# A change to a kernel

A Trainium2 kernel in raw Bass. Each change is traced through the code before it is run; then its result is given, and at the end why.

## The inputs

From the reference program:

~~~python
kernel_name = 'mk_sandwich_d1_jaxref_r8_d82a95'
~~~

The reference program's inputs, by name, type and shape:

~~~text
L0_attn_hidden_states: float32 [2, 1024, 128]
L0_attn_w_q: float32 [128, 128]
L0_attn_w_k: float32 [128, 128]
L0_attn_w_v: float32 [128, 128]
L0_attn_w_b: float32 [128, 4]
L0_attn_conv_q_w: float32 [128, 4]
L0_attn_conv_k_w: float32 [128, 4]
L0_attn_conv_v_w: float32 [128, 4]
L0_attn_fir1: float32 [128, 1]
L0_attn_fir3: float32 [128, 3]
L0_attn_fir7: float32 [128, 7]
L0_attn_fir15: float32 [128, 15]
L0_attn_fir31: float32 [128, 31]
L0_attn_gate_w1: float32 [156, 256]
L0_attn_gate_b1: float32 [256]
L0_attn_gate_w2: float32 [256, 28]
L0_attn_gate_b2: float32 [28]
L0_attn_norm_w: float32 [32]
L0_attn_w_o: float32 [128, 128]
L0_ffn_Wg: float32 [16, 128]
L0_ffn_W1: float32 [16, 128, 128]
L0_ffn_W2: float32 [16, 64, 128]
L0_ffn_Ws1: float32 [128, 256]
L0_ffn_Ws2: float32 [128, 128]
~~~

## The kernel

This version passes the check below. Parts that the changes do not touch are left out, as marked.

~~~python
import concourse.bass as bass
from concourse import mybir
from contextlib import ExitStack
import numpy as np
NB, SEQ, D = 2, 1024, 128
H, DH, C = 4, 32, 32
TILES = 4
TB = SEQ // TILES
TT = NB * TB
NCH = TB // C
G = NB * NCH
A = 4
# ... lines 13 to 18 left out
E, HE, HS = 16, 64, 128
PAIRS = E // 2
# ... lines 21 to 30 left out
C_END = C_SEL + PAIRS * 128
def shape_constants():
# ... lines 33 to 45 left out
    for t in range(PAIRS):
# ... lines 47 to 67 left out
def build(nc, x_dram, w_q, w_k, w_v, w_b, conv_q, conv_k, conv_v, fir1,
# ... lines 69 to 72 left out
    with ctx:
        def sb(name, shape, dt=f32):
            return ctx.enter_context(nc.sbuf_tensor(name, shape, dt))
# ... lines 76 to 82 left out
        headsel = sb("headsel", [32, 2 * A, 128])
        selb = sb("selb", [48, PAIRS, 128], bf16)
        identb = sb("identb", [128, 128], bf16)
        ffn = sb("ffn", [128, 6, TT])
        sg, sc, hT = ffn[:, 0:2, :], ffn[:, 2:4, :], ffn[:, 4:6, :]
        wraw = sb("wraw", [128, 3, 128])
        convw = sb("convw", [128, 3, 4])
        pr = sb("pr", [128, 3, NB, 3 + TB])
        wb_raw = sb("wb_raw", [128, H])
        wb_rep = sb("wb_rep", [128, H, 32])
        toep0 = sb("toep0", [128, NG, 128])
        toep1 = sb("toep1", [128, NG, 64])
        toep2 = sb("toep2", [64, H, 64])
        zeros = sb("zeros", [128, A, HALO * NB])
        fir1_row = sb("fir1_row", [128, 128])
        g1x = sb("g1x", [128, 2 * D])
        g1s = sb("g1s", [NS * H, 2 * D])
        gb1 = sb("gb1", [128, 2])
        g2raw = sb("g2raw", [128, 2, NS * H])
        g2 = sb("g2", [128, 2, NS, H])
        gb2raw = sb("gb2raw", [128, NS * H])
        gb2 = sb("gb2", [128, NS, H])
        normw = sb("normw", [128, 1])
        wo_raw = sb("wo_raw", [128, 128])
        wo = sb("wo", [128, 128])
        wg_raw = sb("wg_raw", [E, 128])
        wgT = sb("wgT", [128, E])
        w1 = sb("w1", [128, PAIRS, 2, 2, HE])
        w2 = sb("w2", [128, PAIRS, 128])
        ws1 = sb("ws1", [128, 2 * HS])
        ws2 = sb("ws2", [128, 128])
        one = sb("one", [128, 1])
        x_all = sb("x_all", [128, TILES, A, 128])
        st = sb("st", [128, (TILES - 1) * A, 6])
        mvx = sb("mvx", [128, (TILES - 1) * A, 2])
        mv1 = sb("mv1", [128, A, 2])
        rs = sb("rs", [128, 4, 2 * A * H])
        rnT = sb("rnT", [2 * A * H, 128])
        aspare = sb("aspare", [128, 96])
        xrs = sb("xrs", [128, 2, TILES * A])
# ... lines 123 to 128 stand in the diff
        xnT = [sb(f"xnT{i}", [128, NB, TB]) for i in range(3)]
        XV = sb("XV", [128, G, 2, C])
        XV = [XV, ffn[:, 0:2, :].rearrange("p u (g w i) -> p (u g) w i", w=2, i=C)]
        kqs = [XV[0].rearrange("p g w i -> p (g w i)").rearrange("p (i n) -> p i n", i=2), ffn[:, 0:2, :]]
        vF = sb("vF", [128, TT])
        vP = [sb(f"vP{i}", [128, TT]) for i in range(2)]
        sq = [sb("sq", [128, 2, TT]), ffn[:, 2:4, :]]
        kq = [sb(f"kq{i}", [128, G, 2, C]) for i in range(2)]
        beta = [sb("beta", [128, TT]), ffn[:, 4, :]]
        betaB = [sb("betaB", [128, G, C]), ffn[:, 5, :].rearrange("p (g i) -> p g i", g=G)]
        v16 = sb("v16", [128, NG, 8 + Q, NB])
        v2 = sb("v2", [64, H, Q, NB])
        vB = [sb(f"vB{i}", [128, G, C]) for i in range(2)]
        E_ = [b[:, 0, :].rearrange("p (g i) -> p g i", g=G) for b in sq]
        tmpB = [b[:, 1, :].rearrange("p (g i) -> p g i", g=G) for b in sq]
        XT = [sb(f"XT{i}", [128, G, C]) for i in range(2)]
        kB = [sb(f"kB{i}", [128, G, C]) for i in range(2)]
        attnT = [sb(f"attnT{i}", [128, G, C]) for i in range(2)]
        S = sb("S", [128, 2, NB, DH])
        r = sb("r", [128, NB, DH])
        u = sb("u", [128, NB, DH])
        oF = sb("oF", [128, TT])
        SM = [sb(f"SM{i}", [128, NS, A, H, DH]) for i in range(2)]
        sel = SM[1][0:48, 0:2, :, :, :].rearrange("e s a h c -> e (s a h c)")
        stat = sb("stat", [128, A, NS, H])
        hid = sb("hid", [128, 2, TT])
        z = sb("z", [128, A, NS * H])
        za = sb("za", [128, A, NS * H])
        ze = sb("ze", [128, A, NS * H])
        zl = sb("zl", [128, A, NS * H])
        wt = sb("wt", [128, NS, A, H])
        wsum = sb("wsum", [128, A, H])
        prod = hid[:, 0, :].rearrange("p (a h c) -> p a h c", a=A, h=H)
        acc = hid[:, 1, :].rearrange("p (a h c) -> p a h c", a=A, h=H)
        ss = sb("ss", [128, A, H])
        oT = sb("oT", [128, TT])
        x2n = sb("x2n", [128, A, 128])
        statT = x2n[0:NS * H, :, :].rearrange("s a n -> s (a n)")
        x2T = [sb(f"x2T{i}", [128, TT]) for i in range(2)]
        rl = sb("rl", [128, A, E])
# ... lines 169 to 176 left out
        cwT = sb("cwT", [48, TT], bf16)
# ... lines 178 to 188 left out
        def bank(i, n=1):
            return PS[:, 512 * i:512 * (i + n)]
# ... lines 191 to 203 left out
        signals = """
            xn_ready     x normalised (DVE)
            xnT_ps       ... transposed, in PSUM
            xnT_ready    x feature-major in SBUF
            proj_ps      v, then k, then q projected, in PSUM
            halo         the last 3 tokens of the tile before are in front of these
            proj_out     v, k, q projected, in SBUF
            v_conv       v convolved
            kq_conv      k, then q: the same
            beta_ps      beta's logits, in PSUM
            kq_silu      silu of k, then of q
            sq_done      their squares
            silu_done    v feature-major
            vb_done      ... token by token within its chunks (DVE)
            vP_done      v in the column order of the token-major streams
            beta_exp     tanh(beta's logits / 2), then beta
            v_spilt      v in DRAM, phase by phase (zeros in front of the first tile too)
            v16_in       ... back in SBUF, as the FIRs' matmuls read it
            ssq_ps       sums of squares per head and token
            rn_ready     inverse norms (DVE)
            rnT_ps       ... transposed, in PSUM
            rnT_ready    ... in SBUF
            rnF_ps       ... a row for each feature, in PSUM
            kq_ready     k and q normalised, k transposed
            gram_ps      k.k and k.q of half the chunks
            e_ready      a half of I + the next level's part of X L, transposed: 2 at the start, then 2 a level
            m_ps         that matrix times the transposes of X and of X L, in PSUM
            xv_ready     X and X L in SBUF, a half of a level
            T_ready      a half of (T diag(beta))^T
            ks_ps        K S of a chunk
            r_ready      v - K S
            u_ps         u = T diag(beta) r, in PSUM
            u_ready      ... in SBUF
            ds_ps        K^T u
            s_ready      the state after a chunk (1 for the zero state)
            o_ps         all outputs of a tile's scan
            fir_ps       a head's four FIRs, in PSUM
            fir_out      ... in the streams' buffer
            vt_ps        v token-major, in PSUM
            vt_out       ... in the streams' buffer
            dt_ps        the scan's result token-major, in PSUM
            dt_out       ... in the streams' buffer
            mix_in       the one-tap stream (Pool)
            xr_ready     1 / sigma of x's rows and -mean / sigma (DVE)
            x1r_ready    the same of x1
            mix_o        the streams mixed
            mix_sq       ... squared
            y_sq         the sums of squares of the rows of the attention's output
            yo_sq        the same of the experts' output
            wcentre      the output weights centred
            oF_ready     the scan's result feature-major in SBUF
            stat_part    six of the streams' mean absolute values
            stat_ready   the streams' mean absolute values
            statT_ps     ... transposed, in PSUM
            statT_ready  ... in SBUF
            hidx_ps      the gate's first layer, x's part
            hid_ps       a half of the gate's first layer
            hid_ready    ... after gelu
            logit_ps     the gate's logits, in PSUM
            z_ready      ... with the bias
            zabs         |z|
            z_exp        exp(-|z|)
            z_ln         ln(1 + exp(-|z|))
            wt_ready     the streams' weights
            mixed        the streams mixed and normalised
            oT_ps        ... transposed, in PSUM
            oT_ready     ... in SBUF
            y_ps         the attention's output
            x2_ready     the experts' input
            x2T_ps       ... transposed, in PSUM
            x2T_ready    ... in SBUF
            router_ps    the router's logits
            re_in        ... less their maximum
            re_out       ... exponentials
            cw_ready     the experts' weights, in three parts
            cwT_ps       ... transposed, in PSUM
            cwT_ready    ... in SBUF
            gate_ps      an expert's gate
            wts_ps       a pair's weights, a row for each hidden unit
            up_ps        an expert's up projection
# ... lines 284 to 290 stand in the diff
        s = {line.split()[0]: sem(line.split()[0]) for line in signals.strip().splitlines()}
        stage_one = "proj_ps proj_out v_conv kq_conv beta_ps kq_silu sq_done silu_done vb_done vP_done beta_exp ssq_ps rn_ready rnT_ps rnT_ready rnF_ps kq_ready gram_ps e_ready m_ps xv_ready T_ready"
        s1 = {name: sem(name + "_1") for name in stage_one.split()}
        def on(k, name):
            return s1[name] if k == 1 else s[name]
        def nth(k):
            return (0, 0, 1, 2)[k]
        block = ctx.enter_context(nc.Block())
        x_v = x_dram.rearrange("b (t q a) d -> b q t (a d)", t=TILES, a=A)
        o_v = out.rearrange("b (t q a) d -> b q t (a d)", t=TILES, a=A)
        proj = [(convw[:, i, :], w) for i, w in ((2, conv_v), (1, conv_k), (0, conv_q))]
        early = [
            (wb_raw[:, :], w_b), (wg_raw[:, :], Wg),
            (headsel[:, :, :], consts[0:32, C_HEAD:C_SEL].rearrange("p (t n) -> p t n", n=128)),
        ]
        late = [
            (fir1_row[:, :], fir1.rearrange("c k -> (c k)").partition_broadcast(128)),
            (g1x[:, :], gate_w1[0:D, :]),
            (gb1[:, :], gate_b1.rearrange("(a p) -> p a", p=128)),
            (g2raw[:, :, :], gate_w2.rearrange("(a p) n -> p a n", p=128)),
            (gb2raw[:, :], gate_b2.partition_broadcast(128)),
            (wo_raw[:, :], w_o), (sel, consts[0:48, C_SEL:C_END]),
            (w2[:, :, :], W2.rearrange("(t e) h d -> (e h) t d", e=2)),
            (ws1[:, :], Ws1), (ws2[:, :], Ws2),
        ]
        late += [(g1s[4 * i:4 * i + 4, :], gate_w1[D + 4 * STREAM[i]:D + 4 * STREAM[i] + 4, :]) for i in range(NS)]
        late += [(normw[32 * h:32 * h + 32, :], norm_w.rearrange("(c a) -> c a", a=1)) for h in range(H)]
        late += [(w1[:, :, i, e, :], W1.rearrange("(t e) d (i h) -> i e d t h", e=2, i=2)[i, e]) for i in range(2) for e in range(2)]
        W_PROJ, W_IN, W_LATE = 16 * (len(proj) + 3), 16 * len(early), 16 * len(late)
        V16_IN = 6
        @block.gpsimd
        def _(eng):
            eng.memset(S[:, :, :, :], 0.0).then_inc(s["s_ready"], 1)
            eng.memset(pr[:, :, :, 0:3], 0.0).then_inc(init, 1)
            eng.memset(zeros[:, :, :], 0.0).then_inc(init, 1)
            eng.memset(one[:, :], 1.0).then_inc(init, 1)
            eng.memset(cw3[:, :, :, :], 0.0).then_inc(init, 1)
            eng.wait_ge(w_late, W_LATE)
            def fir1_stream(k):
                eng.wait_ge(s["vt_out"], k + 1)
# ... lines 331 to 377 left out
        @block.scalar
        def _(eng):
            for t in range(TILES):
                for b in range(NB):
                    eng.dma_start(x_all[b:128:2, t, :, :],
                                  x_v[b, :, t, :]).then_inc(x_in if t else x0_in, 16)
                if t == 0:
                    for i, w in ((2, w_v), (1, w_k), (0, w_q)):
                        eng.dma_start(wraw[:, i, :], w).then_inc(w_proj, 16)
            eng.wait_ge(init, 4)
            spare = [0]
            def tables_of(function):
                c = spare[0]
                spare[0] += 1
                eng.activation(aspare[:, c:c + 1], one[:, :], function)
            tables_of(ACT.Silu)
            def tokens_to_features(k):
                if k > 2:
                    eng.wait_ge(s["hidx_ps"], k - 2)
                eng.wait_ge(s["xnT_ps"], k + 1)
                eng.activation(xnT[k % 3][:, :, :].rearrange("p b (q a) -> p a q b", a=A),
                               bank(bank1(k, 0)).rearrange("p (a q b) -> p a q b", a=A, b=NB), ACT.Copy).then_inc(s["xnT_ready"], 1)
            def x_norm(k):
                eng.wait_ge(s["xr_ready"], k + 1)
                if k > 0:
                    eng.wait_ge(s["xnT_ps"], k)
                for a in range(A):
                    t = eng.activation(xn[:, a, :], x_all[:, k, a, :], ACT.Identity, bias=xrs[:, 1, A * k + a:A * k + a + 1],
                                       scale=xrs[:, 0, A * k + a:A * k + a + 1])
                t.then_inc(s["xn_ready"], 1)
            def mix_square(k):
                eng.wait_ge(s["mix_o"], k + 1)
                eng.activation(prod, acc, ACT.Square).then_inc(s["mix_sq"], 1)
            def y_squares(k):
                eng.wait_ge(s["y_ps"], k + 1)
                for a in range(A):
                    t = eng.activation(ysq[:, 0, a, :], bank(6)[:, 128 * a:128 * a + 128], ACT.Square, accum_out=yss[:, a:a + 1])
                t.then_inc(s["y_sq"], 1)
            def x1_norm(k):
                eng.wait_ge(s["x1r_ready"], k + 1)
# ... lines 418 to 425 stand in the diff
            def scan_out(k):
                eng.wait_ge(s["o_ps"], k + 1)
                eng.activation(oF[:, :].rearrange("p (a q b) -> p b q a", a=A, b=NB),
                               bank(3).rearrange("p (b q a) -> p b q a", a=A, b=NB), ACT.Copy).then_inc(s["oF_ready"], 1)
            def projected(k, i):
                if k > 0:
                    eng.wait_ge(on(k - 1, "v_conv" if i == 2 else "kq_conv"), (nth(k - 1) + 1) * (1 if i == 2 else 2) - (i == 1))
                    eng.activation(pr[:, i, :, 0:3], pr[:, i, :, TB:TB + 3], ACT.Copy).then_inc(s["halo"], 1)
                    eng.wait_ge(s["halo"], 3 * k - i)
                eng.wait_ge(on(k, "proj_ps"), 3 * nth(k) + 3 - i)
                eng.activation(pr[:, i, :, 3:3 + TB], bank(bank1(k, {2: 1, 1: 0, 0: 1}[i])).rearrange("p (b n) -> p b n", b=NB),
                               ACT.Copy).then_inc(on(k, "proj_out"), 1)
            def values(k):
                eng.wait_ge(on(k, "v_conv"), nth(k) + 1)
                eng.activation(vF[:, :], vF[:, :], ACT.Silu).then_inc(on(k, "silu_done"), 1)
            def values_by_phase(k):
                if k > 1:
                    eng.wait_ge(s["vt_ps"], k - 1)
                    eng.wait_ge(s["v_spilt"], 16 * k)
                eng.wait_ge(on(k, "silu_done"), nth(k) + 1)
                eng.activation(vP[k % 2][:, :].rearrange("p (a q b) -> p b q a", a=A, b=NB),
                               vF[:, :].rearrange("p (b q a) -> p b q a", a=A, b=NB), ACT.Copy).then_inc(on(k, "vP_done"), 1)
            def silu_and_square(k, i):
                eng.wait_ge(on(k, "kq_conv"), 2 * nth(k) + i + 1)
                eng.activation(kqs[k == 1][:, i, :], kqs[k == 1][:, i, :], ACT.Silu).then_inc(on(k, "kq_silu"), 1)
                eng.wait_ge(on(k, "kq_silu"), 2 * nth(k) + i + 1)
                eng.activation(sq[k == 1][:, i, :], kqs[k == 1][:, i, :], ACT.Square).then_inc(on(k, "sq_done"), 1)
            def betas(k):
                eng.wait_ge(on(k, "beta_ps"), nth(k) + 1)
                eng.activation(beta[k == 1][:, :], bank(bank1(k, 0)), ACT.Tanh, scale=0.5).then_inc(on(k, "beta_exp"), 1)
                eng.wait_ge(on(k, "beta_exp"), 2 * nth(k) + 1)
                eng.activation(beta[k == 1][:, :], beta[k == 1][:, :], ACT.Copy, bias=0.5, scale=0.5).then_inc(on(k, "beta_exp"), 1)
            def norms_back(k):
                eng.wait_ge(on(k, "rnT_ps"), nth(k) + 1)
                if k > 0:
                    eng.wait_ge(on(k - 1, "rnF_ps"), nth(k - 1) + 1)
                eng.activation(rnT[:, :], bank(bank1(k, 0))[0:2 * A * H, 256:384], ACT.Copy).then_inc(on(k, "rnT_ready"), 1)
            def levels_out(k, i):
                f = i % 2
                w = slice(0 if i > 1 else 1, 2)
                eng.wait_ge(on(k, "m_ps"), 10 * nth(k) + i + 1)
                eng.activation(XV[k == 1][:, 8 * f:8 * f + 8, w, :], bank(bank1(k, f)).rearrange("p (g w i) -> p g w i", g=8, w=2)[:, :, w, :],
                               ACT.Copy).then_inc(on(k, "xv_ready"), 1)
            def scan_u(k, n):
                eng.wait_ge(s["u_ps"], NCH * k + n + 1)
                eng.activation(u[:, :, :], bank(0)[:, 64:128].rearrange("p (b i) -> p b i", b=NB), ACT.Copy).then_inc(s["u_ready"], 1)
            def fir_out(k, h):
# ... lines 473 to 475 left out
                eng.activation(SM[k % 2][:, 0:4, :, h, :].rearrange("p s a (g c) -> p (s a) g c", g=4),
                               bank(FIR_BANKS[h]).rearrange("p (g t c) -> p t g c", g=4, c=8),
                               ACT.Copy).then_inc(s["fir_out"], 1)
            def v_stream(k):
                eng.wait_ge(s["vt_ps"], k + 1)
                eng.activation(SM[k % 2][:, 6, :, :, :].rearrange("p a h c -> p (a h c)"), bank(0), ACT.Copy).then_inc(s["vt_out"], 1)
            def delta_stream(k):
                eng.wait_ge(s["dt_ps"], k + 1)
                eng.activation(SM[k % 2][:, 5, :, :, :].rearrange("p a h c -> p (a h c)"), bank(3), ACT.Copy).then_inc(s["dt_out"], 1)
            def gate_statistics(k):
                eng.wait_ge(s["statT_ps"], k + 1)
                eng.activation(statT.rearrange("s (b q a) -> s a q b", b=NB, a=A),
                               bank(6)[0:NS * H, :].rearrange("s (a q b) -> s a q b", a=A, b=NB),
                               ACT.Copy, scale=1.0 / DH).then_inc(s["statT_ready"], 1)
# ... lines 490 to 502 left out
            def o_features(k):
                eng.wait_ge(s["oT_ps"], k + 1)
                eng.activation(oT[:, :], bank(6), ACT.Copy).then_inc(s["oT_ready"], 1)
            def x2_features(k):
                eng.wait_ge(s["x2T_ps"], k + 1)
                if k > 1:
                    eng.wait_ge(s["up_ps"], (PAIRS + 1) * (k - 1))
                    eng.wait_ge(s["gate_ps"], (PAIRS + 1) * (k - 1))
                eng.activation(x2T[k % 2][:, :], bank(6), ACT.Copy).then_inc(s["x2T_ready"], 1)
# ... lines 512 to 514 left out
            def expert(k, j):
                n = (PAIRS + 1) * k + j
# ... lines 517 to 630 left out
            v_stream(2)
            tables_of(ACT.Ln)
            softplus(1)
            tables_of(ACT.Silu)
            expert(0, 1)
            tokens_to_features(3)
            scan_u(2, 0)
            projected(3, 2)
            projected(3, 1)
            projected(3, 0)
            expert(0, 2)
            scan_u(2, 1)
            scan_u(2, 2)
            values(3)
            values_by_phase(3)
            expert(0, 3)
            silu_and_square(3, 0)
            betas(3)
            scan_u(2, 3)
            expert(0, 4)
            expert(0, 5)
            scan_u(2, 4)
            expert(0, 6)
            scan_u(2, 5)
            scan_u(2, 6)
            expert(0, 7)
            mix_square(1)
            silu_and_square(3, 1)
            scan_u(2, 7)
            scan_out(2)
            delta_stream(2)
            o_features(1)
            y_squares(1)
            expert(0, 8)
            norms_back(3)
            fir_out(3, 0)
            fir_out(3, 1)
            x1_norm(1)
            fir_out(3, 2)
            x2_features(1)
# ... lines 671 to 676 stand in the diff
            levels_out(3, 1)
            fir_out(3, 3)
            v_stream(3)
            levels_out(3, 2)
            levels_out(3, 3)
            expert(1, 1)
            gate_statistics(2)
            tables_of(ACT.Gelu)
            gate(2, 0)
            levels_out(3, 4)
            levels_out(3, 5)
            tables_of(ACT.Silu)
            expert(1, 2)
            tables_of(ACT.Gelu)
            gate(2, 1)
            levels_out(3, 6)
            levels_out(3, 7)
            tables_of(ACT.Ln)
            softplus(2)
            tables_of(ACT.Silu)
            expert(1, 3)
            scan_u(3, 0)
            scan_u(3, 1)
            expert(1, 4)
            scan_u(3, 2)
            scan_u(3, 3)
            expert(1, 5)
            mix_square(2)
            expert(1, 6)
            scan_u(3, 4)
            scan_u(3, 5)
            o_features(2)
            expert(1, 7)
            y_squares(2)
            expert(1, 8)
            scan_u(3, 6)
            x1_norm(2)
            scan_u(3, 7)
            x2_features(2)
            scan_out(3)
# ... lines 717 to 722 stand in the diff
            expert(2, 1)
            gate_statistics(3)
            tables_of(ACT.Gelu)
            gate(3, 0)
            tables_of(ACT.Silu)
            expert(2, 2)
            tables_of(ACT.Gelu)
            gate(3, 1)
            tables_of(ACT.Silu)
            expert(2, 3)
            tables_of(ACT.Ln)
            softplus(3)
            tables_of(ACT.Silu)
            expert(2, 4)
            expert(2, 5)
            expert(2, 6)
            mix_square(3)
            expert(2, 7)
            o_features(3)
            y_squares(3)
# ... lines 743 to 748 stand in the diff
            router_exp(3)
            tables_of(ACT.Silu)
            expert(3, 1)
            expert(3, 2)
            expert(3, 3)
            expert(3, 4)
            expert(3, 5)
# ... lines 756 to 761 stand in the diff
            cnt = [0]
            def link(ins):
                cnt[0] += 1
                ins.then_inc(dve, 1)
                eng.wait_ge(dve, cnt[0])
            V = nc.vector
            def bc(ap, n=G):
                return ap.unsqueeze(1).to_broadcast([128, n, 32])
            def inv_sqrt(n):
                v, y, t = rs[:, 0, 0:n], rs[:, 1, 0:n], rs[:, 2, 0:n]
                i32 = mybir.dt.int32
                link(V.tensor_scalar(y.bitcast(i32), v.bitcast(i32), -0.5, float(0x5F3759DF), ALU.mult, ALU.add))
                for _ in range(3):
                    link(V.tensor_tensor(t, y, y, ALU.mult))
                    link(V.scalar_tensor_tensor(out=t, in0=t, scalar=-0.5, in1=v, op0=ALU.mult, op1=ALU.mult))
                    link(V.scalar_tensor_tensor(out=y, in0=t, scalar=1.5, in1=y, op0=ALU.add, op1=ALU.mult))
            def moments(src, mv, n=A):
                for a in range(n):
                    t = V.bn_stats(st[:, a, :], src(a))
                link(t)
                for a in range(n):
                    t = V.bn_aggr(mv[:, a, :], st[:, a, :])
                return t
            def inverse_sigmas(mv, n=A):
                link(V.tensor_scalar(rs[:, 0, 0:n], mv[:, 0:n, 1], LN_EPS, None, ALU.add))
                inv_sqrt(n)
            def shift_and_scale(dst, mv, n=A):
                V.tensor_copy(dst[:, 0, :], rs[:, 1, 0:n])
                return V.scalar_tensor_tensor(out=dst[:, 1, :], in0=mv[:, 0:n, 0], scalar=-1.0, in1=rs[:, 1, 0:n],
                                              op0=ALU.mult, op1=ALU.mult)
            def add_normalised(k, ps, squares):
                link(V.tensor_scalar(rs[:, 0, 0:A], squares[:, :], 1.0 / D, LN_EPS, ALU.mult, ALU.add))
                inv_sqrt(A)
                for a in range(A):
                    t = V.scalar_tensor_tensor(out=x_all[:, k, a, :], in0=ps[:, 128 * a:128 * a + 128],
                                               scalar=rs[:, 1, a:a + 1], in1=x_all[:, k, a, :], op0=ALU.mult, op1=ALU.add)
                return t
            def norm_x(first, tiles, step):
                n = A * tiles
# ... lines 801 to 817 left out
            def late_weights():
                eng.wait_ge(w_late, W_LATE)
                V.tensor_copy(selb[:, :, :], sel.rearrange("e (t p) -> e t p", t=PAIRS))
# ... lines 821 to 829 left out
            def centre_down():
                eng.wait_ge(w_late, W_LATE)
                V.tensor_reduce(out=wmean[:, 0:PAIRS], in_=w2[:, :, :], op=ALU.add, axis=AX.X)
                link(V.tensor_reduce(out=wmean[:, PAIRS:PAIRS + 1], in_=ws2[:, :], op=ALU.add, axis=AX.X))
                link(V.tensor_scalar(wmean[:, :], wmean[:, :], 1.0 / D, None, ALU.mult))
                V.tensor_tensor(w2[:, :, :], w2[:, :, :], wmean[:, 0:PAIRS].unsqueeze(2).to_broadcast([128, PAIRS, 128]), ALU.subtract)
                V.tensor_scalar(ws2[:, :], ws2[:, :], wmean[:, PAIRS:PAIRS + 1], None, ALU.subtract).then_inc(s["wcentre"], 1)
# ... lines 837 to 988 left out
            def router_rows(k):
                eng.wait_ge(s["cwT_ps"], k + 1)
                if k > 0:
                    eng.wait_ge(s["wts_ps"], PAIRS * k)
                V.tensor_copy(cwT[:, :], bank(6)[0:48, 0:256].bitcast(bf16)).then_inc(s["cwT_ready"], 1)
            def weigh_expert(k, j):
                n = (PAIRS + 1) * k + j
                eng.wait_ge(s["sg_ready"], n + 1)
                eng.wait_ge(s["wts_ps"], PAIRS * k + j)
                V.tensor_tensor(sc[:, n % 2, :], sg[:, n % 2, :], weight_bank(k, j), ALU.mult).then_inc(s["sc_ready"], 1)
            def expert_hidden(k, j):
                n = (PAIRS + 1) * k + j
                if j > 0:
                    eng.wait_ge(s["sc_ready"], PAIRS * k + j)
# ... lines 1003 to 1006 left out
                if n >= 2:
                    eng.wait_ge(s["z_ps"], n - 1)
                V.tensor_tensor(hT[:, n % 2, :], a_[:, n % 2, :], up_bank(k, j), ALU.mult).then_inc(s["h_ready"], 1)
# ... lines 1010 to 1306 left out
        def _(eng):
# ... lines 1308 to 1310 left out
            def mm(o, lhsT, rhs, start=True, stop=True):
                return T.matmul(o, lhsT, rhs, start=start, stop=stop)
# ... lines 1313 to 1320 left out
            def transposes(n, src, cols=128):
                for a in range(A):
                    t = T.transpose(bank(n)[0:cols, 128 * a:128 * a + 128], src(a), ident)
                return t
# ... lines 1325 to 1331 left out
            def projection(k, i):
# ... lines 1333 to 1338 left out
                mm(bank(bank1(k, {2: 1, 1: 0, 0: 1}[i])), wraw[:, i, :], xnT[k % 3][:, :, :]).then_inc(on(k, "proj_ps"), 1)
            def project_beta(k):
# ... lines 1341 to 1343 left out
                mm(bank(bank1(k, 0)), flat(wb_rep[:, :, :]), xnT[k % 3][:, :, :]).then_inc(on(k, "beta_ps"), 1)
            def square_sums(k, i):
# ... lines 1346 to 1348 left out
                for a in range(A):
                    c = 192 + H * (A * i + a)
                    t = mm(bank(bank1(k, 0))[:, c:c + H], sq[k == 1][:, i, 128 * a:128 * a + 128], cst[:, C_ONES:C_ONES + 128:DH])
# ... lines 1352 to 1356 left out
            def norm_rows(k):
# ... lines 1358 to 1360 left out
                for i in range(2):
                    for a in range(A):
                        t = mm(bank(bank1(k, i))[:, 128 * a:128 * a + 128], headsel[:, A * i + a, :], rnT[:, :])
# ... lines 1364 to 1378 left out
            def fir_step(k, h, j):
# ... lines 1380 to 1392 left out
                for m, (w, n) in enumerate(((toep0, 128), (toep1, 64))):
                    mm(o[:, 128 * j:128 * j + n], v16[:, g, 8 - 4 * m:8 - 4 * m + Q, :].rearrange("p q b -> p (q b)"),
                       w[:, g, :], start=j == 0 and m == 0, stop=False)
                if j == 3:
                    mm(o.rearrange("p (g n) -> p g n", g=4)[:, :, 0:16], v2[:, h, :, :].rearrange("p q b -> p (q b)"),
# ... lines 1398 to 1437 left out
            def hidden(k, i):
# ... lines 1439 to 1444 left out
                t = mm(bank(6), g1x[:, 128 * i:128 * i + 128], xnT[k % 3][:, :, :], stop=False)
                if i == 1:
                    t.then_inc(s["hidx_ps"], 1)
                mm(bank(6), g1s[:, 128 * i:128 * i + 128], statT, start=False).then_inc(s["hid_ps"], 1)
            def logits(k):
# ... lines 1450 to 1452 left out
                for a in range(A):
                    for i in range(2):
                        t = mm(bank(6)[:, 28 * a:28 * a + 28], hid[:, i, 128 * a:128 * a + 128],
# ... lines 1456 to 1460 left out
            def output_projection(k):
                eng.wait_ge(s["oT_ready"], k + 1)
                for a in range(A):
                    t = mm(bank(6)[:, 128 * a:128 * a + 128], oT[:, 128 * a:128 * a + 128], wo[:, :])
# ... lines 1465 to 1468 left out
            def router(k):
                eng.wait_ge(s["x2T_ready"], k + 1)
                for a in range(A):
                    t = mm(bank(6)[:, E * a:E * a + E], x2T[k % 2][:, 128 * a:128 * a + 128], wgT[:, :])
# ... lines 1473 to 1479 left out
            def expert_gate(k, j):
                n = (PAIRS + 1) * k + j
                if k == TILES - 1:
                    if j == 0:
                        eng.wait_ge(s["sc_ready"], PAIRS * k)
                    elif j == 1:
                        eng.wait_ge(s["hid_ready"], 2 * k + 2)
                    else:
                        eng.wait_ge(s["sg_ready"], n - 1)
                elif j > 1:
                    eng.wait_ge(s["sc_ready"], PAIRS * k + j - 1)
                elif j > 0:
                    eng.wait_ge(s["sg_ready"], n)
                elif k > 0:
                    eng.wait_ge(s["sc_ready"], PAIRS * k)
                else:
                    eng.wait_ge(w_late, W_LATE)
                    eng.wait_ge(on(1, "T_ready"), 2)
                eng.wait_ge(s["x2T_ready"], k + 1)
                mm(gate_bank(k, j), flat(w1[:, j - 1, 1, :, :]) if j else ws1[:, HS:2 * HS], x2T[k % 2][:, :]).then_inc(s["gate_ps"], 1)
            def expert_weights(k, j):
                if j == 1:
                    eng.wait_ge(s["cwT_ready"], k + 1)
                if k < TILES - 1:
                    eng.wait_ge(s["sg_ready"], (PAIRS + 1) * k + j + 1)
                elif j < 3:
                    eng.wait_ge(s["hid_ready"], 2 * k + 2)
                    eng.wait_ge(on(k, "T_ready"), 2 * nth(k) + 2)
                else:
                    eng.wait_ge(s["sc_ready"], PAIRS * k + j - 2)
                mm(weight_bank(k, j), selb[:, j - 1, :], cwT[:, :]).then_inc(s["wts_ps"], 1)
            def expert_up(k, j):
                n = (PAIRS + 1) * k + j
                if k == TILES - 1 and j > 1:
                    eng.wait_ge(s["h_ready"], n - 1)
                elif k == TILES - 1 and j == 1:
                    eng.wait_ge(on(k, "T_ready"), 2 * nth(k) + 2)
                elif n > 0:
                    eng.wait_ge(s["h_ready"], n)
                else:
                    eng.wait_ge(on(1, "T_ready"), 2)
                eng.wait_ge(s["x2T_ready"], k + 1)
                mm(up_bank(k, j), flat(w1[:, j - 1, 0, :, :]) if j else ws1[:, 0:HS], x2T[k % 2][:, :]).then_inc(s["up_ps"], 1)
            def expert_down(k, j):
                eng.wait_ge(s["h_ready"], (PAIRS + 1) * k + j + 1)
                if j == 0 and k == 0:
# ... lines 1526 to 1535 stand in the diff
            def fir(k, h, first=0, last=4):
                for j in range(first, last):
                    fir_step(k, h, j)
            x_transposes(0)
            projection(0, 2)
            projection(0, 1)
            projection(0, 0)
            project_beta(0)
            keep_warm(7, 21)
            turn_router()
            square_sums(0, 0)
            square_sums(0, 1)
            keep_warm(7, 5)
            keep_warm(7, 9)
            norms_across(0)
            norm_rows(0)
            keep_warm(7, 4)
            grams(0, 0)
            grams(0, 1)
            keep_warm(7, 11)
            level(0, 0)
            keep_warm(7, 5)
            level(0, 1)
            level(0, 2)
            fir(0, 0, 0, 2)
            fir(0, 0, 2, 4)
            fir(0, 1, 0, 2)
            fir(0, 1, 2, 4)
            fir(0, 2, 0, 2)
            fir(0, 2, 2, 4)
            level(0, 3)
            level(0, 4)
            level(0, 5)
            fir(0, 3, 0, 2)
            x_transposes(1)
            fir(0, 3, 2, 4)
            level(0, 6)
            level(0, 7)
            v_tokens(0)
# ... lines 1575 to 1745 left out
            expert_down(0, 4)
            scan_update(2, 4)
            expert_gate(0, 6)
            scan_state(2, 5)
            scan_solve(2, 5)
            expert_weights(0, 6)
            scan_update(2, 5)
            expert_up(0, 6)
            scan_state(2, 6)
            expert_gate(0, 7)
            scan_solve(2, 6)
            expert_down(0, 5)
            scan_update(2, 6)
            scan_state(2, 7)
            scan_solve(2, 7)
            expert_weights(0, 7)
            expert_up(0, 7)
            square_sums(3, 1)
            scan_update(2, 7)
            expert_down(0, 6)
            mixed_transposes(1)
            delta_tokens(2)
            expert_gate(0, 8)
            output_projection(1)
            fir(3, 0, 0, 2)
            fir(3, 0, 2, 4)
            fir(3, 1, 0, 2)
            norms_across(3)
            expert_down(0, 7)
            norm_rows(3)
            fir(3, 1, 2, 4)
            fir(3, 2, 0, 2)
            expert_up(0, 8)
            expert_weights(0, 8)
            fir(3, 2, 2, 4)
            fir(3, 3, 0, 2)
            x2_transposes(1)
            grams(3, 0)
            expert_gate(1, 0)
            router(1)
# ... lines 1786 to 1791 stand in the diff
            level(3, 1)
            level(3, 2)
            router_weights(1)
            expert_gate(1, 1)
            level(3, 3)
            statistics_across(2)
            level(3, 4)
            expert_weights(1, 1)
            hidden(2, 0)
            level(3, 5)
            expert_up(1, 1)
            expert_gate(1, 2)
            hidden(2, 1)
            level(3, 6)
            level(3, 7)
            expert_weights(1, 2)
            expert_up(1, 2)
            logits(2)
            level(3, 8)
            level(3, 9)
            expert_down(1, 0)
            scan_state(3, 0)
            scan_solve(3, 0)
            expert_gate(1, 3)
            expert_down(1, 1)
            expert_down(1, 2)
            scan_update(3, 0)
            expert_weights(1, 3)
            scan_state(3, 1)
            scan_solve(3, 1)
            expert_gate(1, 4)
            scan_update(3, 1)
            scan_state(3, 2)
            expert_weights(1, 4)
            scan_solve(3, 2)
            expert_up(1, 3)
            scan_update(3, 2)
            scan_state(3, 3)
            expert_gate(1, 5)
            scan_solve(3, 3)
            expert_up(1, 4)
            expert_weights(1, 5)
            scan_update(3, 3)
            scan_state(3, 4)
            expert_down(1, 3)
            keep_warm(1, 1)
            expert_gate(1, 6)
            expert_down(1, 4)
            scan_solve(3, 4)
            expert_weights(1, 6)
            expert_up(1, 5)
            scan_update(3, 4)
            scan_state(3, 5)
            mixed_transposes(2)
            scan_solve(3, 5)
            expert_gate(1, 7)
            expert_up(1, 6)
            expert_weights(1, 7)
            output_projection(2)
            scan_update(3, 5)
            scan_state(3, 6)
            expert_down(1, 5)
            expert_down(1, 6)
            expert_up(1, 7)
            expert_gate(1, 8)
            scan_solve(3, 6)
            scan_update(3, 6)
            keep_warm(1, 10)
            scan_state(3, 7)
            expert_weights(1, 8)
            x2_transposes(2)
            scan_solve(3, 7)
            expert_up(1, 8)
            scan_update(3, 7)
            router(2)
# ... lines 1867 to 1872 stand in the diff
            keep_warm(1, 3)
            expert_gate(2, 1)
            statistics_across(3)
            keep_warm(1, 5)
            hidden(3, 0)
            expert_weights(2, 1)
            expert_up(2, 1)
            expert_gate(2, 2)
            expert_down(2, 0)
            hidden(3, 1)
            expert_weights(2, 2)
            expert_up(2, 2)
            expert_down(2, 1)
            expert_gate(2, 3)
            logits(3)
            expert_weights(2, 3)
            expert_up(2, 3)
            expert_gate(2, 4)
            expert_down(2, 2)
            expert_up(2, 4)
            expert_weights(2, 4)
            keep_warm(1, 8)
            expert_down(2, 3)
            expert_gate(2, 5)
            keep_warm(1, 5)
            expert_weights(2, 5)
            expert_up(2, 5)
            expert_gate(2, 6)
            expert_up(2, 6)
            expert_weights(2, 6)
            expert_down(2, 4)
            expert_gate(2, 7)
            keep_warm(1, 2)
            expert_down(2, 5)
            expert_down(2, 6)
            expert_up(2, 7)
            expert_weights(2, 7)
            mixed_transposes(3)
            output_projection(3)
            expert_gate(2, 8)
            expert_weights(2, 8)
# ... lines 1914 to 1919 stand in the diff
            expert_gate(3, 1)
            expert_gate(3, 2)
            expert_up(3, 0)
            expert_up(3, 1)
            expert_gate(3, 3)
            router_weights(3)
            expert_down(3, 0)
            expert_weights(3, 1)
            expert_weights(3, 2)
            expert_up(3, 2)
            expert_gate(3, 4)
            expert_down(3, 1)
            expert_weights(3, 3)
            expert_gate(3, 5)
            expert_up(3, 3)
            expert_weights(3, 4)
            expert_down(3, 2)
            expert_weights(3, 5)
            expert_up(3, 4)
            expert_gate(3, 6)
            expert_weights(3, 6)
            expert_down(3, 3)
            expert_up(3, 5)
            expert_gate(3, 7)
            expert_gate(3, 8)
            expert_up(3, 6)
            expert_weights(3, 7)
            expert_down(3, 4)
            expert_down(3, 5)
            expert_up(3, 7)
            expert_weights(3, 8)
            expert_up(3, 8)
# ... lines 1952 to 1957 stand in the diff
def kernel(**inputs):
    import numpy as _np
    import concourse.bacc as _bacc
    from concourse import mybir as _mybir
    from concourse.bass_utils import run_bass_kernel_spmd as _run
    nc = _bacc.Bacc("TRN2", target_bir_lowering=False, num_devices=1)
    arrays, args = {}, []
    for name in ["L0_attn_" + n for n in _INS] + ["L0_ffn_" + n for n in _FFN]:
        arrays[name] = _np.ascontiguousarray(inputs[name])
    arrays["shape_constants"] = shape_constants()
    for i, t in enumerate(fir_matrices(*(inputs["L0_attn_fir%d" % k] for k in FIRS))):
        arrays["fir_matrix%d" % i] = t
    for name, a in arrays.items():
        args.append(nc.dram_tensor(name, a.shape, _mybir.dt.from_np(a.dtype), kind="ExternalInput").ap())
    out = nc.dram_tensor("out", (NB, SEQ, D), _mybir.dt.float32, kind="ExternalOutput").ap()
    v_phases = nc.dram_tensor("v_phases", (D, A, (HALO + SEQ // A) * NB), _mybir.dt.float32, kind="Internal").ap()
    build(nc, *args, v_phases, out)
    r = _run(nc, [arrays], core_ids=[0])
    return r.results[0]["out"]
~~~

## The check

Each version is built for the chip and then run in the instruction-level simulator with its race detector on. The run must end, and the outputs must be finite and agree with the reference within bounds. A version can fail by a data race, a semaphore race, a deadlock, NaN or inf, wrong values, a read of memory that it has not written, or a refusal by the build. The simulator fills memory that was never written with NaN and refuses most reads of bytes that still belong to an earlier tile.

## Change 1, to the kernel above

~~~diff
--- before.py
+++ after.py
@@ -123,6 +123,7 @@
         x1rs = sb("x1rs", [128, 2, A])
         ysq = sb("ysq", [128, 2, A, 128])
         yss = sb("yss", [128, A])
+        yoF = sb("yoF", [128, TT])
         wmean = sb("wmean", [128, PAIRS + 1])
         wmo = sb("wmo", [128, 1])
         xn = sb("xn", [128, A, 128])
@@ -284,7 +285,9 @@
             sg_ready     silu of the gate
             sc_ready     ... times the weight
             h_ready      an expert's hidden layer
-            z_ps         an expert's part of the sum, token-major
+            z_ps         an expert's part of the sum, feature-major
+            yoF_ready    the sum in SBUF
+            yo_ps        ... token-major, in PSUM
             y_ready      the tile's result
             y_stored     ... in DRAM
         """
@@ -418,8 +421,13 @@
                 for a in range(A):
                     t = eng.activation(x2n[:, a, :], x_all[:, k, a, :], ACT.Identity, bias=x1rs[:, 1, a:a + 1], scale=x1rs[:, 0, a:a + 1])
                 t.then_inc(s["x2_ready"], 1)
+            def result_features(k):
+                eng.wait_ge(s["z_ps"], (PAIRS + 1) * (k + 1))
+                if k > 0:
+                    eng.wait_ge(s["yo_ps"], k)
+                eng.activation(yoF[:, :], bank(7), ACT.Copy).then_inc(s["yoF_ready"], 1)
             def yo_squares(k):
-                eng.wait_ge(s["z_ps"], (PAIRS + 1) * (k + 1))
+                eng.wait_ge(s["yo_ps"], k + 1)
                 for a in range(A):
                     t = eng.activation(ysq[:, 1, a, :], bank(7)[:, 128 * a:128 * a + 128], ACT.Square, accum_out=yoss[:, a:a + 1])
                 t.then_inc(s["yo_sq"], 1)
@@ -671,6 +679,7 @@
             levels_out(3, 0)
             tables_of(ACT.Exp)
             router_exp(1)
+            result_features(0)
             yo_squares(0)
             tables_of(ACT.Silu)
             expert(1, 0)
@@ -717,6 +726,7 @@
             tables_of(ACT.Exp)
             router_exp(2)
             delta_stream(3)
+            result_features(1)
             yo_squares(1)
             tables_of(ACT.Silu)
             expert(2, 0)
@@ -743,6 +753,7 @@
             expert(2, 8)
             x1_norm(3)
             x2_features(3)
+            result_features(2)
             yo_squares(2)
             expert(3, 0)
             tables_of(ACT.Exp)
@@ -756,6 +767,7 @@
             expert(3, 6)
             expert(3, 7)
             expert(3, 8)
+            result_features(3)
             yo_squares(3)
         @block.vector
         def _(eng):
@@ -1526,10 +1538,11 @@
                     eng.wait_ge(s["wcentre"], 1)
                 if j == 0 and k > 0:
                     eng.wait_ge(s["y_ready"], k)
-                for a in range(A):
-                    t = mm(bank(7)[:, 128 * a:128 * a + 128], hT[:, ((PAIRS + 1) * k + j) % 2, 128 * a:128 * a + 128],
-                           w2[:, j - 1, :] if j else ws2[:, :], start=j == 0 and a == 0, stop=j == PAIRS and a == A - 1)
-                t.then_inc(s["z_ps"], 1)
+                mm(bank(7), w2[:, j - 1, :] if j else ws2[:, :], hT[:, ((PAIRS + 1) * k + j) % 2, :],
+                   start=j == 0, stop=j == PAIRS).then_inc(s["z_ps"], 1)
+            def result_back(k):
+                eng.wait_ge(s["yoF_ready"], k + 1)
+                transposes(7, lambda a: yoF[:, 128 * a:128 * a + 128]).then_inc(s["yo_ps"], 1)
             def keep_warm(n, times):
                 for _ in range(times):
                     mm(bank(n)[:, 0:128], ident, ident)
@@ -1786,6 +1799,7 @@
             grams(3, 1)
             level(3, 0)
             expert_down(0, 8)
+            result_back(0)
             fir(3, 3, 2, 4)
             v_tokens(3)
             expert_up(1, 0)
@@ -1867,6 +1881,7 @@
             delta_tokens(3)
             expert_down(1, 7)
             expert_down(1, 8)
+            result_back(1)
             expert_gate(2, 0)
             expert_up(2, 0)
             router_weights(2)
@@ -1914,6 +1929,7 @@
             expert_up(2, 8)
             expert_down(2, 7)
             expert_down(2, 8)
+            result_back(2)
             x2_transposes(3)
             router(3)
             expert_gate(3, 0)
@@ -1952,6 +1968,7 @@
             expert_down(3, 6)
             expert_down(3, 7)
             expert_down(3, 8)
+            result_back(3)
 _INS = ["hidden_states", "w_q", "w_k", "w_v", "w_b", "conv_q_w", "conv_k_w", "conv_v_w", "fir1",
         "gate_w1", "gate_b1", "gate_w2", "gate_b2", "norm_w", "w_o"]
 _FFN = ["Wg", "W1", "W2", "Ws1", "Ws2"]
~~~

### Trace

1. Hunks in order.
 - Allocation: new SBUF tensor yoF [128, TT], fp32. TT = NB * TB = 2 * 256 = 512, so 2048 bytes per partition.
 - Signals: z_ps is redescribed as feature-major; yoF_ready and yo_ps are new semaphores.
 - ACT functions: result_features(k) is new and copies bank 7 into yoF; yo_squares(k) now waits on yo_ps instead of z_ps.
 - ACT schedule: result_features(0), (1), (2) and (3), each directly before yo_squares of the same tile.
 - PE functions: expert_down becomes one matmul over the whole of bank 7; result_back(k) is new and transposes yoF into bank 7.
 - PE schedule: result_back(0), (1), (2) and (3), each directly after expert_down(k, 8).

2. Operands of the new matmul. `mm(bank(7), w2[:, j - 1, :] if j else ws2[:, :], hT[...])` has lhsT [128 hidden, 128 d] and rhs [128 hidden, 512 tokens], so the output is [128 d, 512]. That is 2048 bytes, exactly one bank. The old code used the same contraction with the operands swapped. The Trainium skill's PSUM page limits a matmul's output to one bank, and 512 fp32 columns meet that limit.

3. Accumulation flags. Nine matmuls per tile, j = 0..8, start at j == 0 and stop at j == PAIRS == 8. Every later j hits all 512 columns, whose bits j = 0 has set. Could the transposes in between spoil the next group? The next tile's j = 0 starts with start=True, which clears the bank's bits, so no stale sum survives.

4. Count of z_ps. One increment per call before and after. result_features(0) waits for 9, (1) for 18, (2) for 27, (3) for 36. expert_hidden's `eng.wait_ge(s["z_ps"], n - 1)` keeps its meaning, one increment per expert and hT slot.

5. Order within bank 7. PE finishes the ninth matmul, ACT reads at z_ps >= 9(k+1), yoF_ready fires on completion of that copy, and PE then writes the transposes behind `eng.wait_ge(s["yoF_ready"], k + 1)`. ACT reads again behind yo_ps >= k+1. Are the four transposes covered by one increment? It rides on the last, and matmuls complete in program order on that engine, so it covers all four. The next tile's j = 0 waits for y_ready. The DVE lines that read bank 7 and raise y_ready are left out.

6. yoF itself. First write: result_features(0). First read: result_back(0), behind yoF_ready >= 1. Overwrite for k > 0 waits for yo_ps >= k, set after the transposes have read it. No unwritten byte is read, and the layout fits: column 128a+p of yoF becomes partition p of block a, as bank 7 held before.

7. The handshake now makes PE wait for ACT in the middle of its stream, so each tile's program order must be matched on both engines. Previously expert_down ended without waiting for ACT at this point.
 Tile 0, ACT: levels_out(3, 0), router_exp(1), result_features(0). PE: router(1), grams(3, 1), level(3, 0), expert_down(0, 8), result_back(0). levels_out(3, 0) needs m_ps from level(3, 0), which PE issues earlier. router_exp(1) depends on router(1), also earlier, through DVE lines that are left out. The printed lines show no cycle.

8. Tile 1, ACT: x2_features(2), scan_out(3), router_exp(2), delta_stream(3), result_features(1). PE: x2_transposes(2), scan_update(3, 7), router(2), ..., delta_tokens(3), expert_down(1, 7), expert_down(1, 8), result_back(1). delta_stream(3) waits for dt_ps, from delta_tokens(3), which precedes result_back(1). x2_features(2) waits for x2_transposes(2), also earlier. Again every printed PE producer comes before the wait.

9. Tile 2, ACT: expert(2, 8), x1_norm(3), x2_features(3), result_features(2), yo_squares(2). PE: expert_down(2, 7), expert_down(2, 8), result_back(2), x2_transposes(3), router(3). Here the order differs from tiles 0 and 1: x2_transposes(3) follows result_back(2).
 What does x2_features(3) wait for? `eng.wait_ge(s["x2T_ps"], k + 1)`, so x2T_ps >= 4. x2T_ps is described as "... transposed, in PSUM", and one x2_transposes call per tile serves it, the fourth being x2_transposes(3). The body of that function is left out, but no other printed call produces the fourth tile's transposes.

10. Following the loop. PE stands at result_back(2) on yoF_ready >= 3. The third yoF_ready increment comes only from result_features(2). ACT must first pass x2_features(3), which stands on x2T_ps >= 4. That increment comes only from x2_transposes(3), behind PE's stopped wait. Can either queue step past? The Trainium skill's tensor-engine page allows only weight loads to be pulled ahead, with matmuls in program order, and ACT is strict FIFO. A semaphore wait in the stream therefore holds both sides. Neither wait is ever met.

11. Was the cycle there before? In the old code PE ran from expert_down(2, 8) straight into x2_transposes(3), and yo_squares(2) waited only for z_ps >= 27. ACT could wait for x2_transposes(3) freely. The cycle is new.

12. Tile 3: ACT has expert(3, 8), result_features(3), yo_squares(3); PE has expert_down(3, 8), result_back(3) at the end. ACT's predecessors are served by earlier PE work, so this tile would close. It is never reached.

13. Space and semaphores. yoF adds 2 KiB per partition, and the total cannot be formed because allocations are left out. Two more semaphores are small against the 256 on the core, of which some are reserved. Nothing here shows a refusal.

14. Weighing. The mathematics, bank 7 handovers and yoF lifetime hold as far as printed. The circular wait at tile 2, result_back(2) against x2_features(3), arises on every schedule because it follows from program order alone. The forecast is that PE and ACT stop for ever there.

Verdict before the run: it deadlocks (chance of passing: 3 in 100).

### Result

The version deadlocked.

~~~text
DeadlockException: Deadlock detected!
simulate(): machine quiescent with 49 timeline(s) still parked — deadlock:
  core 0 I-151: parked on SemWait { wait: SyncWait { sync_type: semaphore, id: 198, ant_name: Some("y_ready"), wait_mode: sem_ge_imm, wait_value: Some(3), wait_reg: None }, receive_overhead_ns: 0 }
  core 0 I-2366: parked on SemWait { wait: SyncWait { sync_type: semaphore, id: 183, ant_name: Some("router_ps"), wait_mode: sem_ge_imm, wait_value: Some(4), wait_reg: None }, receive_overhead_ns: 7 }
  core 0 I-6431: parked on SemWait { wait: SyncWait { sync_type: semaphore, id: 196, ant_name: Some("yoF_ready"), wait_mode: sem_ge_imm, wait_value: Some(3), wait_reg: None }, receive_overhead_ns: 29 }
[cut]
~~~

## Trying a fix

Steps 9 and 10 of the trace found this fault. I-6431, parked on `yoF_ready` at 3, is `result_back(2)`. The waits on `router_ps` 4 and `y_ready` 3 likely follow downstream; the message is cut before any `x2T_ps` entry. `result_features(2)` must precede `x2_features(3)`.

~~~diff
--- before.py
+++ after.py
@@ -753,6 +753,6 @@
             expert(2, 8)
             x1_norm(3)
+            result_features(2)
             x2_features(3)
-            result_features(2)
             yo_squares(2)
             expert(3, 0)
~~~

`result_features(2)` needs `z_ps` 27 and `yo_ps` 2. PE raises both before `result_back(2)`, and `x1_norm(3)` stays ahead, so the loop opens without a new dependence. `yo_squares(2)` stays after `x2_features(3)`, which PE can then serve. No count or space changes. Waiting for `yoF_ready` 3 shows that tiles 0 and 1 passed their handshakes. A fault in tile 3, or wrong values hidden by the deadlock, remains the small risk. Chance of passing: 92 in 100.

The patched version passed the check.

The pass confirms the cause and the cure: the copy of bank 7 now precedes the wait that needs later tensor work; the patched version was not run on a chip. All of the change is kept. `x2_features(3)` gives up its place ahead of that copy. By the printed order, `result_back(2)` directly behind `x2_transposes(3)` would also serve, untested. What the try calls likely rests on left-out lines.

## Why change 1 failed

The deciding rule is from the Trainium skill's tensor-engine page: matmuls keep program order and ScalarE is strict FIFO, so two queues that each hold the other's producer behind a wait cannot move, and a chip would hang too (not run). Before the change no call stood between `expert_down(2, 8)` and `x2_transposes(3)`, so the tensor queue reached those transposes without waiting for a copy that the scalar queue issues behind `x2_features(3)`.

The trace in hindsight. The forecast was right, and steps 9 and 10 decided it. Step 9 rested on the left-out body of `x2_transposes`, inferring one `x2T_ps` increment per tile; the message and the pass of the patched version agree with it. Step 5 left the vector engine's reads of bank 7 open, and step 13 the space total; that pass settles both for the simulator. The tile 3 order in step 12 also passed there.

To carry over. When a change inserts a wait on another engine's new result into an in-order queue, list, for every tile, what the other queue must finish before that result, and check that none of it waits, directly or through a third engine, for work issued behind the new wait; one tile may be ordered differently from the rest.
